# A change to a kernel

A Trainium2 kernel in raw Bass. Each change is traced through the code before it is run; then its result is given, and at the end why.

## The inputs

From the reference program:

~~~python
kernel_name = 'mk_seq_postln_d1_jaxref_r4_5ff5ba'
~~~

The reference program's inputs, by name, type and shape:

~~~text
L0_attn_x: float32 [4, 1024, 512]
L0_attn_wq: float32 [512, 512]
L0_attn_bq: float32 [512]
L0_attn_wk: float32 [512, 512]
L0_attn_bk: float32 [512]
L0_attn_wv: float32 [512, 512]
L0_attn_bv: float32 [512]
L0_attn_wo: float32 [512, 512]
L0_attn_bo: float32 [512]
L0_ffn_gate_w: float32 [8, 512]
L0_ffn_w_gate: float32 [8, 256, 512]
L0_ffn_w_up: float32 [8, 256, 512]
L0_ffn_w_down: float32 [8, 512, 256]
L0_ffn_sh_gate: float32 [512, 512]
L0_ffn_sh_up: float32 [512, 512]
L0_ffn_sh_down: float32 [512, 512]
L0_ffn_se_gate_w: float32 [1, 512]
~~~

## The kernel

This version passes the check below. Parts that the changes do not touch are left out, as marked.

~~~python
from contextlib import ExitStack
import concourse.bass as bass
from concourse import mybir
ALU = mybir.AluOpType
ACT = mybir.ActivationFunctionType
AX = mybir.AxisListType
F32 = mybir.dt.float32
F32R = mybir.dt.float32r
BF16 = mybir.dt.bfloat16
I32 = mybir.dt.int32
U32 = mybir.dt.uint32
P = 128
B, S, D = 4, 1024, 512
HEADS = 16
HD = D // HEADS
C = D // P
HG = P // HD
G = HEADS // HG
HALF = 512
NHALF = S // HALF
KT = S // P
EPS = 1e-5
STEPS = NHALF * KT
PROJ = 4
TILES = KT // NHALF
# ... lines 26 to 32 stand in the diff
PRE_UNTIL = 61
INVERT = (36, 24)
FOLD = 2
FOLD_DVE = 1
NORM_AFTER, SPLIT_W_AFTER = (11, 9), 13
X_AFTER = {(1, 15): (0, 1), (2, 1): (2, 3), (2, 3): (4, 5), (2, 5): (6, 7)}
def folds(loc):
    return loc // FOLD * (FOLD - 1) + max(loc % FOLD, 1)
EXPS_BETWEEN = {3: ((0, 0), (0, 1)), 4: ((0, 2),), 5: ((0, 3), (1, 0), (1, 1)), 6: ((1, 2),), 7: ((1, 3),)}
RING = 2
SIDE_RING = 3
TAIL_RING = 4
def side_plan(with_proj):
    plan = [[] for _ in range(STEPS * SLOTS)]
    room = sorted([*range(PRE_UNTIL), *PRE_TWICE])
    assert len(room) == PRE
# ... lines 49 to 59 stand in the diff
    for slot in plan:
        for i, unit in enumerate(slot):
            place[unit] = count
            slot[i] = (*unit, count)
            if unit[0] in ("pre", "row"):
                count += 1
    return plan, place, count
PLAN, PLACE, SIDE = side_plan(True)
PLAN_LAST, PLACE_LAST, _ = side_plan(False)
assert SIDE % SIDE_RING == 0
def attention(nc, x, xT, wkqT, wvT, woT, bq, bk, bv, bo, x2, passed):
    inv_rows = nc.dram_tensor("inv_rows", (HG, HALF), F32, kind="Internal").ap()
    with ExitStack() as ctx:
        def sb(name, shape, dt=F32):
            return ctx.enter_context(nc.sbuf_tensor(name, shape, dt))
        def sem(name):
            return ctx.enter_context(nc.semaphore(name))
        ident = sb("ident", [P, P])
        ones = sb("ones", [P, HD])
        bkq = sb("bkq", [P, 2, G])
        bv_bc = sb("bv_bc", [P, D])
        bo_bc = sb("bo_bc", [P, D])
        stage = sb("stage", [P, 2, HALF])
        wkq_hi = sb("wkq_hi", [P, 2, C, P], F32R)
        wkq_lo = sb("wkq_lo", [P, 2, C, P], F32R)
        wv_hi = sb("wv_hi", [P, C, D], F32R)
        wv_lo = sb("wv_lo", [P, C, D], F32R)
        acc = sb("acc", [P, HG, HALF])
        wo = acc
        x_hi = sb("x_hi", [P, C, S], F32R)
        x_lo = sb("x_lo", [P, C, S], F32R)
        kq = sb("kq", [P, 4, S], F32R)
        K_LO, K_HI, Q_HI, Q_LO = range(4)
        HI, LO = (K_HI, Q_HI), (K_LO, Q_LO)
        kq_stack = [sb(f"kq_stack{i}", [P, 2, HG, S], F32R) for i in range(2)]
        k_stack, q_stack = [[stack[:, sel] for stack in kq_stack] for sel in range(2)]
        v_sb = sb("v_sb", [P, KT, D])
        probs = sb("probs", [P, 2, HG, HALF])
        ctx_sb = sb("ctx_sb", [P, G, S])
        first_wv = ctx_sb[:, 0:2, :].rearrange("p g (a d) -> p (g a) d", d=D)
        def first_w(n):
            return ctx_sb[:, 2 + n, :].rearrange("p (s c o) -> p s c o", s=2, c=C)
        max_half = sb("max_half", [P, HG * KT, NHALF])
        max_q = sb("max_q", [P, HG * KT])
        max_row = sb("max_row", [HG * TILES, NHALF, P], F32R)
        x_nat = probs[:].rearrange("p a h d -> p (a h) d")
        assert 8 * HALF == KT * D
        res = sb("res", [P, 2, D])
        rsum, rinv = res[:, 0, :], res[:, 1, :]
        sum_few = sb("sum_few", [P, HALF // HD])
        inv_few = sb("inv_few", [P, HALF // HD])
# ... lines 111 to 113 left out
        minus_half = sb("minus_half", [P, 1])
        rstd = sb("rstd", [P, KT, 1])
        minus_mean = sb("minus_mean", [P, KT, 1])
        shift = sb("shift", [P, KT, 1])
        ps_s = ctx.enter_context(nc.psum_tensor("ps_s", [P, RING, HALF], F32))
        ps_ctx = ctx.enter_context(nc.psum_tensor("ps_ctx", [P, HALF], F32))
        ps_sum = ctx.enter_context(nc.psum_tensor("ps_sum", [P, HALF], F32))
        ps_side = ctx.enter_context(nc.psum_tensor("ps_side", [P, TAIL_RING, HALF], F32))
        ps_proj = ps_side[:, SIDE_RING, :]
        const_in = sem("const_in")
        bias_in = sem("bias_in")
        passed_sp = sem("passed_sp")
        const_set = sem("const_set")
        wv_split = sem("wv_split")
        w_in = [sem("w_in0"), sem("w_in1")]
        w_split = sem("w_split")
        x_in = [sem("x_in0"), sem("x_in1")]
        x_split = sem("x_split")
        wv_in = sem("wv_in")
        x_first = [sem(f"x_first{i}") for i in range(4)]
        w_high, x_high, wv_high = sem("w_high"), sem("x_high"), sem("wv_high")
        side_ready = sem("side_ready")
        side_free = sem("side_free")
        proj_ready = sem("proj_ready")
        proj_hi = sem("proj_hi")
        proj_free = sem("proj_free")
        stacked = [sem(f"stacked{h}") for h in range(HG)]
        max_made = sem("max_made")
        row_in = [sem(f"row_in{half}") for half in range(NHALF)]
        scores_ready = sem("scores_ready")
        probs_ready = sem("probs_ready")
        pv_done = sem("pv_done")
        ctx_taken = sem("ctx_taken")
        sum_taken = sem("sum_taken")
        sum_done = sem("sum_done")
        folded = sem("folded")
        folded_dve = sem("folded_dve")
        wo_in = sem("wo_in")
        few_in = sem("few_in")
        inverted = sem("inverted")
        rows_out = sem("rows_out")
        rinv_in = sem("rinv_in")
        ctx_done = sem("ctx_done")
        tail_ready = sem("tail_ready")
        tail_free = sem("tail_free")
        xnat_in = [sem(f"xnat_in{i}") for i in range(KT // 2)]
        xbias = sem("xbias")
        ln_chain = sem("ln_chain")
        aggr_made = sem("aggr_made")
        var_made = sem("var_made")
        rstd_made = sem("rstd_made")
        x2_ready = sem("x2_ready")
        x2_out = [sem(f"x2_out{t}") for t in range(KT)]
        def res_of(t):
            return x_nat[:, t - 2, :] if 2 <= t < 6 else res[:, t % 2, :]
        block = ctx.enter_context(nc.Block())
        BSTEPS = G * STEPS
        HEADS_B = HG * BSTEPS
        SPREAD = 16 * 3
        CONSTS = 16 * 2
        SUMS = BSTEPS // FOLD
        FOLDS = SUMS * (FOLD - 1)
        FOLD_POOL = HG - FOLD_DVE
        TAIL = 2 * KT
        CHUNKS = C * NHALF
        def base_of(m):
            return (m + 1) * SIDE
        def side_in(last, loc, slot):
            g, i = loc // STEPS, loc % STEPS * SLOTS + slot
            if last and g == G - 1:
                return []
            return (PLAN_LAST if last and g == G - 2 else PLAN)[i]
        def places(last, g):
            return PLACE_LAST if last and g == G - 2 else PLACE
        def prologue():
            chunks = [(t, c, None) for t in range(KT) for c in range(C)]
            units = [(0, 0, what) for slot in PLAN for what in slot]
            first = len(chunks) // 4
            yield from chunks[:first]
            done = first
            for i, unit in enumerate(units):
                yield unit
                while done < len(chunks) and (done - first) * len(units) <= i * (len(chunks) - first):
                    yield chunks[done]
                    done += 1
        @block.sync
        def _(sp):
            def load_w(b, n, g):
                for sel in range(2):
                    if g == 1:
                        sp.wait_ge(x_split, b * CHUNKS + 2 * CHUNKS)
                    else:
                        sp.wait_ge(w_split, 2 * n)
                    sp.dma_start(stage[:, sel, :].rearrange("p (c o) -> p c o", c=C), wkqT[g, :, sel]).then_inc(w_in[sel], 16)
            def load_x(b, n, pieces):
                for i in pieces:
                    c, half = i % C, i // C
                    if i < 2:
                        sp.wait_ge(w_split, 2 * n + i + 1)
                    else:
                        sp.wait_ge(x_split, b * CHUNKS + i - 1)
                    sp.sem_inc(passed_sp, 1)
                    sp.dma_start(stage[:, i % 2, :],
                                 xT[bass.ds(b, 1), :, c, half * HALF:(half + 1) * HALF].rearrange(
                                     "a p t -> (a p) t")).then_inc(x_in[i % 2], 16)
            def spread(n, par, m=None, between={}):
                sp.wait_ge(proj_free, PROJ * (n + 1))
# ... lines 221 to 230 left out
            def send_rows(par, half):
                to = q_stack[par][3 * HD:3 * HD + 1, :, half * HALF:(half + 1) * HALF]
                for h in range(HG):
                    sp.dma_start(to[:, h, :].rearrange("a (j q) -> a j q", q=P).bitcast(F32),
                                 max_row[h * TILES:(h + 1) * TILES, half, :].bitcast(F32)).then_inc(row_in[half], 16)
            def row(m, g, half, last):
                sp.wait_ge(side_free, base_of(m) + places(last, g)[("row", half)] + 1)
                send_rows((g + 1) % 2, half)
# ... lines 239 to 253 left out
            def body(b, m, g, last):
                if g:
                    invert((b * G + g) * NHALF - 1)
# ... lines 257 to 259 left out
                invert((b * G + g) * NHALF, g == 0)
# ... lines 261 to 272 left out
                if x_chunks:
                    load_x(b + 1, m + 3, range(4, CHUNKS))
# ... lines 275 to 277 left out
            def tail(b, last=False):
# ... lines 279 to 282 left out
                invert((b + 1) * G * NHALF - 1)
# ... lines 284 to 296 left out
            for i in range(4):
                c, half = i % 2 * 2, i // 2
                sp.dma_start(x_nat[:, 2 * i:2 * i + 2, :],
                             xT[0, :, c:c + 2, half * HALF:(half + 1) * HALF]).then_inc(x_first[i], 16)
                if i == 1:
                    for sel, src in ((0, bk), (1, bq)):
                        sp.dma_start(bkq[:, sel, :], src).then_inc(bias_in, 16)
# ... lines 304 to 322 left out
        def _(pool):
# ... lines 324 to 339 left out
            def split_w(n):
                for sel in range(2):
                    pool.wait_ge(w_in[sel], 16 * (n - 1))
                    pool.sem_inc(passed, 1)
                    split(wkq_hi[:, sel], wkq_lo[:, sel], stage[:, sel, :].rearrange("p (c o) -> p c o", c=C),
                          w_high, 2 * n + sel + 1, w_split)
            def split_x(b, chunks):
                for i in chunks:
                    c, half = i % C, i // C
                    pool.wait_ge(x_in[i % 2], 16 * ((b - 1) * (CHUNKS // 2) + i // 2 + 1))
                    pool.sem_inc(passed, 1)
                    at = (slice(None), c, slice(half * HALF, (half + 1) * HALF))
                    split(x_hi[at], x_lo[at], stage[:, i % 2, :], x_high, b * CHUNKS + i + 1, x_split)
            def projected(n):
                pool.wait_ge(proj_ready, PROJ * (n + 1))
            def normalise(b, g, half):
                k = (b * G + g) * NHALF + half
                out = ctx_sb[:, g, half * HALF:(half + 1) * HALF]
# ... lines 358 to 365 left out
                    if t >= 1:
                        s = t - 1
                        pool.wait_ge(var_made, b * KT + t)
                        nc.gpsimd.tensor_tensor(rstd[:, s, :], var_eps[:, s, :], minus_half[:],
                                                ALU.pow).then_inc(rstd_made, 1)
                        pool.wait_ge(rstd_made, 2 * (b * KT + t) - 1)
                        nc.gpsimd.tensor_tensor(shift[:, s, :], minus_mean[:, s, :], rstd[:, s, :],
                                                ALU.mult).then_inc(rstd_made, 1)
            pool.wait_ge(wv_in, 32)
            projected(0)
            nc.gpsimd.tensor_copy(wkq_hi[:], first_w(1)).then_inc(w_high, 2)
            pool.wait_ge(w_high, 4)
            nc.gpsimd.tensor_tensor(wkq_lo[:], first_w(1), wkq_hi[:].bitcast(F32), ALU.subtract).then_inc(w_split, 2)
            projected(1)
            split_w(2)
            pool.wait_ge(const_in, CONSTS)
            def fold(b, loc):
                i, j = loc // FOLD, loc % FOLD
                for h in range(FOLD_POOL):
                    pool.wait_ge(probs_ready, b * HEADS_B + HG * loc + h + 1)
                    if j == 1 and i and h == 0:
                        pool.wait_ge(sum_done, b * SUMS + i)
                    if j == 1 and i == 0 and h == 0:
                        pool.wait_ge(tail_free, b * TAIL + KT)
                    if j > 1:
                        pool.wait_ge(folded, (b * FOLDS + folds(loc) - 2) * FOLD_POOL + h + 1)
                    nc.gpsimd.tensor_tensor(acc[:, h, :], probs[:, (loc - 1) % 2, h, :] if j == 1 else acc[:, h, :],
                                            probs[:, loc % 2, h, :], ALU.add).then_inc(folded, 1)
            def batch(b, last):
                for loc in range(BSTEPS):
                    g, at = loc // STEPS, loc % STEPS
                    if loc % FOLD:
                        fold(b, loc)
                    if at == NORM_AFTER[1] and g:
                        normalise(b, g - 1, 1)
                    if at == NORM_AFTER[0]:
                        normalise(b, g, 0)
                    if at == SPLIT_W_AFTER and not (last and g > 0):
                        projected(b * G + g + 2)
                        split_w(b * G + g + 3)
                    if (g, at) in X_AFTER and not last:
                        split_x(b + 1, X_AFTER[g, at])
                normalise(b, G - 1, 1)
                add_bo(b)
            with pool.Fori(0, B - 1) as b:
                batch(b, False)
            batch(B - 1, True)
        @block.tensor
        def _(pe):
            def three(out, terms, first, last):
# ... lines 416 to 442 stand in the diff
                    if qh == 0 and j == 0 and half == 0:
                        pe.wait_ge(stacked[h], SPREAD * (m + 2))
                    if not (isinstance(at, int) and at < SIDE_RING):
                        pe.wait_ge(side_free, at - SIDE_RING + 1)
                    nc.tensor.matmul(bank, q_stack[par][0:3 * HD, h, t * P:(t + 1) * P],
                                     k_stack[par][0:3 * HD, h, half * HALF:(half + 1) * HALF],
                                     start=True, stop=True).then_inc(side_ready, 1)
                elif kind == "row":
                    pe.wait_ge(side_free, at - SIDE_RING + 1)
                    pe.wait_ge(max_made, NHALF * (m + 1) + u + 1)
                    nc.tensor.transpose(bank[0:HG * TILES, 0:P], max_q[:, u * HG * TILES:(u + 1) * HG * TILES],
                                        ident[:]).then_inc(side_ready, 1)
            def scores(b, loc, h):
                g, half, kt = loc // STEPS, loc // KT % NHALF, loc % KT
                par = g % 2
                if loc % KT == 0 and h == 0:
                    pe.wait_ge(row_in[half], 16 * HG * (b * G + g + 1))
                if loc * HG + h >= RING:
                    pe.wait_ge(probs_ready, b * HEADS_B + loc * HG + h - RING + 1)
                nc.tensor.matmul(ps_s[:, (loc * HG + h) % RING, :], k_stack[par][0:3 * HD + 1, h, kt * P:(kt + 1) * P],
                                 q_stack[par][0:3 * HD + 1, h, half * HALF:(half + 1) * HALF],
                                 start=True, stop=True).then_inc(scores_ready, 1)
            def weighted(b, loc):
                g, kt = loc // STEPS, loc % KT
                pe.wait_ge(probs_ready, b * HEADS_B + HG * (loc + 1))
                if kt == 0 and loc:
                    pe.wait_ge(ctx_taken, b * G * NHALF + loc // KT)
                for h in range(HG):
                    done = nc.tensor.matmul(ps_ctx[h * HD:(h + 1) * HD, :],
                                            v_sb[:, kt, (g * HG + h) * HD:(g * HG + h + 1) * HD],
                                            probs[:, loc % 2, h, :], start=kt == 0, stop=kt == KT - 1)
                done.then_inc(pv_done, 1)
            def row_sums(b, loc):
                kt = loc % KT
                pe.wait_ge(folded, (b * FOLDS + folds(loc)) * FOLD_POOL)
                if FOLD_DVE:
                    pe.wait_ge(folded_dve, (b * FOLDS + folds(loc)) * FOLD_DVE)
                if kt == FOLD - 1 and loc >= KT:
                    pe.wait_ge(sum_taken, b * G * NHALF + loc // KT)
                for h in range(HG):
                    done = nc.tensor.matmul(ps_sum[h * HD:(h + 1) * HD, :], ones[:], acc[:, h, :],
                                            start=kt == FOLD - 1, stop=kt == KT - 1)
                done.then_inc(sum_done, 1)
            def v_tile(u, t, bank, ring, chunks=range(C)):
                if not (isinstance(u, int) and u < ring) and 0 in chunks:
                    pe.wait_ge(tail_free, u - ring + 1)
                for c in chunks:
                    xh, xl = x_hi[:, c, t * P:(t + 1) * P], x_lo[:, c, t * P:(t + 1) * P]
                    wh, wl = wv_hi[:, c, :], wv_lo[:, c, :]
                    done = three(bank, ((xh, wh), (xl, wh), (xh, wl)), c == 0, c == C - 1)
                if C - 1 in chunks:
                    done.then_inc(tail_ready, 1)
            def o_tile(u, t, bank, parts):
                pe.wait_ge(tail_free, u - TAIL_RING + 1)
                for g in range(G):
                    done = nc.tensor.matmul(bank, ctx_sb[:, g, t * P:(t + 1) * P], parts[g],
                                            start=g == 0, stop=g == G - 1)
                done.then_inc(tail_ready, 1)
            def batch(b, last):
                for loc in range(BSTEPS):
                    g = loc // STEPS
                    for slot in range(SLOTS):
                        if loc + 1 < BSTEPS:
                            scores(b, loc + 1, slot)
                        if loc == 0 and slot < SIDE_RING:
                            pe.wait_ge(tail_free, b * TAIL + KT - (2 - slot if slot < 2 else 0) - (slot < 2))
                        for kind, u, place in side_in(last, loc, slot):
                            side_unit(b, b * G + g, g, kind, u, place)
                        if slot == SLOTS - 1:
                            weighted(b, loc)
                            if loc % FOLD == FOLD - 1:
                                row_sums(b, loc)
            for i in range(2):
                pe.wait_ge(w_split, 2)
            for u in range(PROJ):
                if u >= 2:
# ... lines 519 to 525 stand in the diff
                if what is None:
                    v_tile(t, t, ps_s[:, t % RING, :], RING, [c])
                else:
                    side_unit(-1, -1, -1, *what)
            pe.wait_ge(tail_free, KT)
            for h in range(HG):
                scores(0, 0, h)
            with pe.Fori(0, B - 1) as b:
                batch(b, False)
                pe.wait_ge(side_free, base_of(b * G + G))
                for t in range(KT):
                    v_tile(b * TAIL + KT + t, t, ps_side[:, t % TAIL_RING, :], TAIL_RING)
                pe.wait_ge(wo_in, 16 * (b + 1))
                for t in range(KT):
                    if t % (KT // NHALF) == 0:
                        pe.wait_ge(ctx_done, (b + 1) * G * NHALF - (t == 0))
                    o_tile(b * TAIL + 2 * KT + t, t, ps_side[:, (KT + t) % TAIL_RING, :],
                           [wo[:, g, :] for g in range(G)])
                    if t == 4:
                        for h in range(RING):
                            scores(b + 1, 0, h)
                    if t in (5, 6) and t - 5 + RING < HG:
                        scores(b + 1, 0, t - 5 + RING)
            b = B - 1
            batch(b, True)
            pe.wait_ge(wo_in, 16 * (B + 1))
            for t in range(KT):
                if t % (KT // NHALF) == 0:
                    pe.wait_ge(ctx_done, (b + 1) * G * NHALF - (t == 0))
                o_tile(b * TAIL + KT + t, t, ps_side[:, t % TAIL_RING, :],
                       [stage[:, 0, :], stage[:, 1, :], wo[:, 2, :], wo[:, 3, :]])
        @block.scalar
        def _(act):
            def high(n, u, bank, g):
                sel, half = u // 2, u % 2
                act.wait_ge(proj_ready, PROJ * n + u + 1)
                if not (isinstance(n, int) and n == 0):
                    for s in stacked:
                        act.wait_ge(s, SPREAD * n)
# ... lines 565 to 572 stand in the diff
                    act.wait_ge(pv_done, b * BSTEPS + loc - 1)
                    if h < FOLD_POOL:
                        act.wait_ge(folded, (b * FOLDS + folds(loc - 2) - 1) * FOLD_POOL + h + 1)
                    else:
                        act.wait_ge(folded_dve, (b * FOLDS + folds(loc - 2) - 1) * FOLD_DVE + h - FOLD_POOL + 1)
                else:
                    if h == 0:
                        act.wait_ge(tail_free, b * TAIL + KT // 2 * (loc + 1))
                    if loc == 0:
                        act.wait_ge(x2_out[h + 2], 16 * (b + 1))
                nc.scalar.activation(probs[:, loc % 2, h, :], ps_s[:, (loc * HG + h) % RING, :],
                                     ACT.Exp, scale=HD ** -0.5).then_inc(probs_ready, 1)
            def take(b, loc):
                k = b * G * NHALF + loc // KT
                g, half = loc // STEPS, loc // KT % NHALF
                act.wait_ge(pv_done, b * BSTEPS + loc + 1)
                nc.scalar.activation(ctx_sb[:, g, half * HALF:(half + 1) * HALF], ps_ctx[:],
                                     ACT.Identity).then_inc(ctx_taken, 1)
                act.wait_ge(sum_done, b * SUMS + (loc + 1) // FOLD)
                if loc >= KT:
                    act.wait_ge(few_in, 16 * HG * k)
                else:
                    act.wait_ge(x2_out[6], 16 * (b + 1))
                nc.scalar.activation(rsum, ps_sum[:], ACT.Identity).then_inc(sum_taken, 1)
            def norm(b, t):
                act.wait_ge(rstd_made, 2 * (b * KT + t + 1))
                nc.scalar.activation(res_of(t), res_of(t), ACT.Identity, bias=shift[:, t, :],
                                     scale=rstd[:, t, :]).then_inc(x2_ready, 1)
            def batch(b, last):
                for loc in range(BSTEPS):
                    g = loc // STEPS
                    for slot in range(SLOTS):
                        if 1 <= loc < BSTEPS - 1:
                            exps(b, loc + 1, slot)
                        for kind, u, place in side_in(last, loc, slot):
                            side_unit(b * G + g, g, kind, u, place)
                    if loc % KT == KT - 1:
                        take(b, loc)
            act.wait_ge(x_first[0], 32)
            nc.scalar.activation(wkq_hi[:], first_w(0), ACT.Copy).then_inc(w_high, 2)
            for i in range(CHUNKS):
                c, half = i % C, i // C
                act.wait_ge(x_first[i // 2], 32 if i < 2 else 16)
                nc.scalar.activation(x_hi[:, c, half * HALF:(half + 1) * HALF], x_nat[:, i, :],
                                     ACT.Copy).then_inc(x_high, 1)
            act.wait_ge(bias_in, 32)
            for u in range(PROJ):
                high(0, u, ps_side[:, u % 2, :], 0)
                act.wait_ge(wv_in, 32)
                nc.scalar.activation(wv_hi[:, u, :], first_wv[:, u, :], ACT.Copy).then_inc(wv_high, 1)
# ... lines 623 to 638 left out
        def _(dve):
            def low(n, u, bank, g):
                sel, half = u // 2, slice(u % 2 * HALF, (u % 2 + 1) * HALF)
                dve.wait_ge(proj_hi, n * PROJ + u + 1)
# ... lines 643 to 645 left out
                nc.vector.scalar_tensor_tensor(out=kq[:, LO[sel], half], in0=bank, scalar=bkq[:, sel, g:g + 1],
                                               in1=kq[:, HI[sel], half].bitcast(F32), op0=ALU.add,
                                               op1=ALU.subtract).then_inc(proj_free, 1)
            def side_unit(m, g, kind, u, place):
                at = base_of(m) + place
                bank = ps_side[:, (base_of(g) + place) % SIDE_RING, :]
                if kind == "low":
                    low(m + 2, u, ps_proj, (g + 2) % G)
                elif kind == "pre":
                    dve.wait_ge(side_ready, at + 1)
                    nc.vector.reduce_max(max_half[:, u // 2, u % 2:u % 2 + 1], bank, AX.X).then_inc(side_free, 1)
# ... lines 657 to 662 left out
                elif kind == "row":
# ... lines 664 to 666 left out
                    nc.vector.tensor_copy(max_row[:, u, :], bank[0:HG * TILES, 0:P]).then_inc(side_free, 1)
# ... lines 668 to 672 left out
            def fold(b, loc):
                i, j = loc // FOLD, loc % FOLD
                for h in range(FOLD_POOL, HG):
# ... lines 676 to 678 left out
                    if j == 1 and i == 0 and h == FOLD_POOL:
                        dve.wait_ge(tail_free, b * TAIL + KT)
# ... lines 681 to 684 left out
            def batch(b, last):
                for loc in range(BSTEPS):
                    g = loc // STEPS
                    for slot in range(SLOTS):
                        for kind, u, place in side_in(last, loc, slot):
                            side_unit(b * G + g, g, kind, u, place)
                        if slot == 1 and loc % FOLD:
                            fold(b, loc)
                        for half, at in enumerate(INVERT):
                            k = (b * G + g) * NHALF + half
                            if loc % STEPS * SLOTS + slot == at and (g or half == 0):
                                invert(k if half == 0 else k - NHALF, half == 0 and g == 0)
            def v_tile(u, t, bank):
                dve.wait_ge(tail_ready, u + 1)
                nc.vector.tensor_tensor(v_sb[:, t, :], bank, bv_bc[:], ALU.add).then_inc(tail_free, 1)
            def o_tile(u, b, t, bank):
                k = b * KT + t
                dve.wait_ge(tail_ready, u + 1)
                dve.wait_ge(xbias, k + 1)
                if t >= 6:
                    dve.wait_ge(x2_out[t - 6], 16 * (b + 2))
                if t == 1:
                    dve.wait_ge(ctx_done, (b + 1) * G * NHALF)
                nc.vector.tensor_tensor(res_of(t), bank, x_nat[:, t, :], ALU.add).then_inc(tail_free, 1)
                dve.wait_ge(tail_free, u + 1)
                nc.vector.bn_stats(stats[:, t, :], res_of(t)).then_inc(ln_chain, 1)
                dve.wait_ge(const_in, CONSTS)
                dve.wait_ge(ln_chain, k + 1)
                nc.vector.bn_aggr(mv[:, t, :], stats[:, t, :]).then_inc(aggr_made, 1)
                dve.wait_ge(aggr_made, k + 1)
                nc.vector.tensor_scalar(minus_mean[:, t, :], mv[:, t, 0:1], -1.0, None, ALU.mult)
                nc.vector.tensor_scalar(var_eps[:, t, :], mv[:, t, 1:2], EPS, None, ALU.add).then_inc(var_made, 1)
            dve.wait_ge(w_high, 2)
            nc.vector.tensor_tensor(wkq_lo[:], first_w(0), wkq_hi[:].bitcast(F32), ALU.subtract).then_inc(w_split, 2)
            for i in range(CHUNKS):
                at = (slice(None), i % C, slice(i // C * HALF, (i // C + 1) * HALF))
                dve.wait_ge(x_high, i + 1)
                nc.vector.tensor_tensor(x_lo[at], x_nat[:, i, :], x_hi[at].bitcast(F32),
                                        ALU.subtract).then_inc(x_split, 1)
            dve.wait_ge(bias_in, 32)
            for u in range(PROJ):
                low(0, u, ps_side[:, u % 2, :], 0)
                dve.wait_ge(wv_high, u + 1)
                nc.vector.tensor_tensor(wv_lo[:, u, :], first_wv[:, u, :], wv_hi[:, u, :].bitcast(F32),
                                        ALU.subtract).then_inc(wv_split, 1)
            dve.wait_ge(const_in, CONSTS)
            for t, c, what in prologue():
                if what is None:
                    if c == C - 1:
                        v_tile(t, t, ps_s[:, t % RING, :])
                else:
                    side_unit(-1, -1, *what)
            with dve.Fori(0, B - 1) as b:
                batch(b, False)
                for t in range(KT):
                    v_tile(b * TAIL + KT + t, t, ps_side[:, t % TAIL_RING, :])
                    if t == 2:
                        invert((b + 1) * G * NHALF - 1)
                for t in range(KT):
                    o_tile(b * TAIL + 2 * KT + t, b, t, ps_side[:, (KT + t) % TAIL_RING, :])
            b = B - 1
            batch(b, True)
            invert((b + 1) * G * NHALF - 1)
            for t in range(KT):
                o_tile(b * TAIL + KT + t, b, t, ps_side[:, t % TAIL_RING, :])
TOKENS = B * S
TT = TOKENS // P
E = 8
H = 256
CH = H // P
NT = 2 * TT + E
SLOTS_ALL = NT * P
RW = 16
def static(t, n):
    return isinstance(t, int) and t < n
def in_groups(eng, group):
    last = TT // 4 - 1
    group(0, 0, True, False)
    group(1, 1, False, False)
    with eng.Fori(1, TT // 8 - 1) as j:
        for g in range(2):
            group(2 * j + g, g, False, False)
    group(last - 1, 0, False, False)
    group(last, 1, False, True)
def scores(nc, x2, shared, stage, rw, weights_hi_lo, route, sgate_all, ident):
    with ExitStack() as ctx:
        def sb(name, shape, dt=F32):
            return ctx.enter_context(nc.sbuf_tensor(name, shape, dt))
        def sem(name):
            return ctx.enter_context(nc.semaphore(name))
        rw_raw = sb("rw_raw", [P, C, RW])
        rw_hi = sb("rw_hi", [P, C, RW], F32R)
        rw_lo = sb("rw_lo", [P, C, RW], F32R)
        x_t = sb("x_r", [P, 4, D])
        xT_hi = sb("xT_hi_r", [P, 2, C, 4 * P], F32R)
        xT_lo = sb("xT_lo_r", [P, 2, C, 4 * P], F32R)
        sT = sb("sT", [RW, 2, 4 * P])
        th = sb("th", [P, TT])
        ps_t = ctx.enter_context(nc.psum_tensor("pr_t", [P, 4, D], F32))
        ps_s = ctx.enter_context(nc.psum_tensor("pr_s", [P, 2, 4 * P], F32))
        ps_b = ctx.enter_context(nc.psum_tensor("pr_b", [P, 4, RW], F32))
        st_in = [sem(f"st_in{i}") for i in range(3)]
        st_high = sem("st_high")
        st_split = sem("st_split")
        rw_zero, rw_in, rw_high, rw_split = sem("rw_zero"), sem("rw_in"), sem("rw_high"), sem("rw_split")
        x_in = [sem(f"xr_in{i}") for i in range(4)]
        t_ready, t_hi, t_lo = sem("r_t_ready"), sem("r_t_hi"), sem("r_t_lo")
        sc_ready, sc_taken = sem("sc_ready"), sem("sc_taken")
        passed = sem("passed_s")
        back_ready, sc_done = sem("back_ready"), sem("sc_done")
        th_done, gate_done = sem("th_done"), sem("gate_done")
        block = ctx.enter_context(nc.Block())
        @block.sync
        def _(sp):
            def load_tile(t, s):
                sp.dma_start(x_t[:, s, :], x2[bass.ds(t * P, P), :]).then_inc(x_in[s], 16)
            sp.wait_ge(rw_zero, 1)
# ... lines 802 to 825 left out
        def _(pe):
# ... lines 827 to 835 left out
            def score(q, g):
# ... lines 837 to 840 left out
                for c in range(C):
                    xh, xl = xT_hi[:, g, c, :], xT_lo[:, g, c, :]
                    for i, (w, m) in enumerate(((rw_hi, xh), (rw_lo, xh), (rw_hi, xl))):
# ... lines 844 to 870 left out
        def _(act):
            def high(q, g):
                if not static(q, 2):
                    act.wait_ge(sc_ready, q - 1)
                for s in range(4):
                    act.wait_ge(t_ready, 4 * q + s + 1)
                    nc.scalar.activation(xT_hi[:, g, :, s * P:(s + 1) * P],
                                         ps_t[:, s, :].rearrange("p (c t) -> p c t", c=C), ACT.Copy).then_inc(t_hi, 1)
            def group(q, g, first, last):
                if first:
                    high(q, g)
                if not last:
                    high(q + 1, 1 - g)
# ... lines 884 to 889 left out
        def _(dve):
            def low(q, g):
# ... lines 892 to 907 left out
            def group(q, g, first, last):
                if first:
                    low(q, g)
                if not last:
                    low(q + 1, 1 - g)
# ... lines 913 to 930 left out
def combine_plan():
    steps = []
    for i in range(TT - COVER):
        made = [(COVER + i - 1, False)] if i else []
        if i < COVER:
            made.append((i, True))
        steps.append(made)
    steps.append([(TT - 1, False)])
# ... lines 939 to 942 left out
def feed_forward(nc, x2, sgu_hi, sgu_lo, sd_hi, sd_lo, wgu, wd, base, y, gu_sb, wd_sb, route, sgate_all, weights, pos,
                 tile_expert, ident, out, passed):
    with ExitStack() as ctx:
        def sb(name, shape, dt=F32):
            return ctx.enter_context(nc.sbuf_tensor(name, shape, dt))
        def sem(name):
            return ctx.enter_context(nc.semaphore(name))
        def psum(name, shape):
            return ctx.enter_context(nc.psum_tensor(name, shape, F32))
# ... lines 952 to 1155 left out
        def _(pe):
# ... lines 1157 to 1167 left out
            def three(out, a, b, c, last_c):
                for i, (w, m) in enumerate(((a[0], b[0]), (a[1], b[0]), (a[0], b[1]))):
                    done = nc.tensor.matmul(out, w, m, start=c == 0 and i == 0, stop=c == last_c and i == 2)
                return done
            def up(t):
# ... lines 1173 to 1178 left out
                for k in range(2):
                    for c in range(C):
                        done = three(ps_gu[:, k, :], (xT_hi[:, t % 2, c, :], xT_lo[:, t % 2, c, :]),
# ... lines 1182 to 1193 left out
            def down(t):
# ... lines 1195 to 1200 left out
                for c in range(C):
                    done = three(ps_d[:, t % 2, :], (hT_hi[:, t % 2, c, :], hT_lo[:, t % 2, c, :]),
# ... lines 1203 to 1573 left out
def moe(nc, x2, shg, shu, shd, rw, wgu, wd, out, passed):
    base = nc.dram_tensor("base", (TOKENS, D), F32, kind="Internal").ap()
    y = nc.dram_tensor("y_slots", (SLOTS_ALL, D), F32, kind="Internal").ap()
# ... lines 1577 to 1602 left out
def build(nc, x, xT, wkqT, wvT, woT, bq, bk, bv, bo, shg, shu, shd, rw, wgu, wd, out):
    x2 = nc.dram_tensor("x2", (TOKENS, D), F32, kind="Internal").ap()
# ... lines 1605 to 1607 left out
def kernel(L0_attn_x, L0_attn_wq, L0_attn_bq, L0_attn_wk, L0_attn_bk, L0_attn_wv, L0_attn_bv, L0_attn_wo,
# ... lines 1609 to 1639 left out
    drams = {n: nc.dram_tensor(n, a.shape, F32, kind="ExternalInput").ap() for n, a in arrays.items()}
    out = nc.dram_tensor("out", (TOKENS, D), F32, kind="ExternalOutput").ap()
# ... lines 1642 to 1644 left out
~~~

## The check

Each version is built for the chip and then run in the instruction-level simulator with its race detector on. The run must end, and the outputs must be finite and agree with the reference within bounds. A version can fail by a data race, a semaphore race, a deadlock, NaN or inf, wrong values, a read of memory that it has not written, or a refusal by the build. The simulator fills memory that was never written with NaN and refuses most reads of bytes that still belong to an earlier tile.

## Change 1, to the kernel above

~~~diff
--- before.py
+++ after.py
@@ -26,7 +26,9 @@
 BLOCK_PRE = HG * TILES * NHALF
 PRE = NHALF * BLOCK_PRE
 SLOTS = 4
-PROJ_FROM, PROJ_EVERY, PROJ_UNIT = 2, 3, 14
+PROJ_FROM, PROJ_UNIT = 1, 14
+PROJ_SLOTS = (0, 1, 2, 3, 4, 4, 5, 6, 7, 8, 9, 10)
+UNIT = 3 * C
 LOW_LATER = 2
 ROW_SLOTS = (40, 63)
 PRE_TWICE = (15, 31, 47)
@@ -49,11 +51,11 @@
     for u, slot in enumerate(room):
         plan[slot].append(("pre", u))
     if with_proj:
-        for i in range(PROJ * C):
-            slot = PROJ_FROM + PROJ_UNIT * (i // C) + PROJ_EVERY * (i % C)
+        for i in range(PROJ * UNIT):
+            slot = PROJ_FROM + PROJ_UNIT * (i // UNIT) + PROJ_SLOTS[i % UNIT]
             plan[slot].append(("proj", i))
-            if i % C == C - 1:
-                plan[slot + LOW_LATER].append(("low", i // C))
+            if i % UNIT == UNIT - 1:
+                plan[slot + LOW_LATER].append(("low", i // UNIT))
     for half, slot in enumerate(ROW_SLOTS):
         plan[slot].append(("row", half))
     place, count = {}, 0
@@ -416,27 +418,26 @@
                 for i, (w, m) in enumerate(terms):
                     done = nc.tensor.matmul(out, w, m, start=first and i == 0, stop=last and i == 2)
                 return done
-            def piece(n, u, c, bank):
-                sel, half = u // 2, u % 2
-                wh, wl = wkq_hi[:, sel, c, :], wkq_lo[:, sel, c, :]
-                xh = x_hi[:, c, half * HALF:(half + 1) * HALF]
-                xl = x_lo[:, c, half * HALF:(half + 1) * HALF]
-                done = three(bank, ((wh, xh), (wl, xh), (wh, xl)), c == 0, c == C - 1)
-                if c == C - 1:
+            def product(u, r, bank):
+                sel, half, c = u // 2, u % 2, r // 3
+                w = (wkq_hi, wkq_lo, wkq_hi)[r % 3][:, sel, c, :]
+                xs = (x_hi, x_hi, x_lo)[r % 3][:, c, half * HALF:(half + 1) * HALF]
+                done = nc.tensor.matmul(bank, w, xs, start=r == 0, stop=r == UNIT - 1)
+                if r == UNIT - 1:
                     done.then_inc(proj_ready, 1)
             def side_unit(b, m, g, kind, u, place):
                 at = base_of(m) + place
                 bank = ps_side[:, (base_of(g) + place) % SIDE_RING, :]
                 par = (g + 1) % 2
                 if kind == "proj":
-                    n, i, c = m + 2, u // C, u % C
-                    if i == 0 and c == 0:
+                    n, i, r = m + 2, u // UNIT, u % UNIT
+                    if i == 0 and r == 0:
                         pe.wait_ge(w_split, 2 * n + 2)
-                    if c == 0:
+                    if r == 0:
                         pe.wait_ge(proj_free, PROJ * n + i)
-                    if g == 2 and i < NHALF:
-                        pe.wait_ge(x_split, (b + 1) * CHUNKS + i * C + c + 1)
-                    piece(n, i, c, ps_proj)
+                    if g == 2 and i < NHALF and r % 3 == 0:
+                        pe.wait_ge(x_split, (b + 1) * CHUNKS + i * C + r // 3 + 1)
+                    product(i, r, ps_proj)
                 elif kind == "pre":
                     qh, h, j, half = u // BLOCK_PRE, u // (TILES * NHALF) % HG, u // NHALF % TILES, u % NHALF
                     t = qh * TILES + j
@@ -519,7 +520,8 @@
                     pe.wait_ge(proj_free, u - 1)
                 for c in range(C):
                     pe.wait_ge(x_split, u % 2 * C + c + 1)
-                    piece(0, u, c, ps_side[:, u % 2, :])
+                    for k in range(3):
+                        product(u, 3 * c + k, ps_side[:, u % 2, :])
             pe.wait_ge(wv_split, C)
             pe.wait_ge(const_set, 5)
             for t, c, what in prologue():
@@ -565,8 +567,8 @@
                 nc.scalar.activation(kq[:, HI[sel], half * HALF:(half + 1) * HALF], bank, ACT.Identity,
                                      bias=bkq[:, sel, g:g + 1]).then_inc(proj_hi, 1)
             def side_unit(m, g, kind, u, place):
-                if kind == "proj" and u % C == C - 1:
-                    high(m + 2, u // C, ps_proj, (g + 2) % G)
+                if kind == "proj" and u % UNIT == UNIT - 1:
+                    high(m + 2, u // UNIT, ps_proj, (g + 2) % G)
             def exps(b, loc, h):
                 act.wait_ge(scores_ready, b * HEADS_B + HG * loc + h + 1)
                 if loc >= 2:
~~~

### Trace

1. The diff, hunk by hunk.
 - Constants: `PROJ_FROM` goes 2 to 1, `PROJ_EVERY` goes, `PROJ_SLOTS` (12 entries) and `UNIT = 12` come.
 - `side_plan`: 48 single-matmul "proj" units instead of 16 triples; "low" follows the last of each 12.
 - PE: `piece` becomes `product`; the waits on `w_split`, `proj_free` and `x_split` are re-indexed; bank `ps_proj`, which is `ps_side[:, 3]`.
 - PE prologue: `product(u, 3 * c + k, ...)` into `ps_side[:, u % 2]`.
 - ACT: `high` runs on `u % UNIT == UNIT - 1`.

2. Slots by hand. Before, u=0 ran in slots 2, 5, 8, 11 with low at 13. Now u=0 has 1,2,3,4,5,5,6,7,8,9,10,11, with low at 13. Projection 1 has 15..25, low 27; projection 3 has 43..53, low 55. The last slot is the same and stays below 64. `count` grows only for "pre" and "row", so `SIDE` and the places are unchanged.

3. Is the arithmetic the same? `r // 3` is c, and `r % 3` picks (hi,hi), (lo,hi), (hi,lo), as the old terms did. `start` at r=0 and `stop` at r=11 match the old first and last. The increment of `proj_ready` stays one per projection, at r=11. The other matmuls between the products go to banks 0..2 of `ps_side`, `ps_s`, `ps_ctx` and `ps_sum`. The Trainium skill says that a first matmul clears bits only in its own 2 KiB bank, so the open group in bank 3 survives. The prologue makes the same twelve matmuls in the same order. This closes.

4. Can `proj_free` or `high` go wrong? At r=0, `pe.wait_ge(proj_free, PROJ * n + i)`: for i=1 at slot 15 it needs the low of slot 13, which needs `high` at ACT slot 11 and the PE's r=11 at slot 11. All lie earlier in each queue. The count per n stays 4, so `projected(n)` still finds `PROJ * (n + 1)`.

5. Does an earlier `x_split` wait deadlock? In g=2, chunk 2 is now wanted at slot 6 (step 1), formerly 8. Pool splits (2,3) after its fold at loc=33. That fold needs `probs_ready` for loc 33, whose scores the PE issued in step 32, and `sum_done` 16 of the batch, issued in step 31. Chunk 4 is wanted at slot 15; pool splits it after loc 35, whose scores came in step 34 and whose `sum_done` 17 came in step 33. Chunk 6 is wanted at slot 20, after loc 37's scores in step 36. Chunk 7 at slot 23 is split in the same call as chunk 6. Part of the loading queue's order is not printed, but no printed line makes these need a later PE slot.

6. Moving the first product from slot 1+1 to slot 1: who used bank 3 just before? At the tail of each looped batch, `o_tile(..., ps_side[:, (KT + t) % TAIL_RING, :])` puts t=4,5,6,7 in banks 0,1,2,3. DVE reads tile t in `nc.vector.tensor_tensor(res_of(t), bank, x_nat[:, t, :], ALU.add).then_inc(tail_free, 1)`. After the prologue's 8 and one batch's 8 v tiles and 8 o tiles, `tail_free` is 24 for b=1. So 24 = `b * TAIL + KT` means that tile 7, bank 3, was read.

7. What does the PE wait for at loc=0? The line is `pe.wait_ge(tail_free, b * TAIL + KT - (2 - slot if slot < 2 else 0) - (slot < 2))`. For b=1:
 - slot 0: 24-2-1 = 21, tiles 0..4 read, bank 0 free;
 - slot 1: 24-1-1 = 22, tiles 0..5 read, bank 1 free;
 - slot 2: 24, all read, bank 3 free.
 The old first product in slot 2 stood behind 24. The new r=0, in slot 1, stands behind 22 only. It writes `ps_proj`, bank 3, with `start=True`, while tiles 6 and 7 may be unread.

8. Does another wait in front of r=0 cover tile 7? `w_split` at 2n+2 with n=b*G+2 comes from pool's step 13 of the previous batch's g=3, before the tail. `proj_free` at `PROJ * n` comes from the previous lows, also before it. `side_free` waits of the "pre" units in slots 0 and 1 concern banks 0..2 of earlier units. None depends on DVE's read of tile 7.

9. Do the scores in front of it? `scores(b, 1, 1)` waits for `probs_ready` of 4+1-2+1 = 4 above `b * HEADS_B`, i.e. the exp (0,3). That exp has loc=0: the `tail_free` wait at h=0 asks `KT // 2` = 4, four o tiles; and `x2_out[5]` asks for tile 5's store. Only the exp (1,0) asks `tail_free` for 8 tiles, and it follows (0,3).

10. Does ACT order put (0,3) after `norm` of tile 7? The tail lines of ACT are left out, but `EXPS_BETWEEN` has (0,3) at key 5, and (1,2), (1,3) at 6 and 7. The PE also shows early exps: after o_tile 5 it issues `scores(b + 1, 0, 2)`, which needs exp (0,0) before o_tile 6 exists. Tile 5's store goes back to `norm(5)`, to `rstd_made` 12, to pool's iteration t=6, which waits for `var_made` of 6 tiles. DVE sets that before o_tile 6. So the chain ends at tile 5, and DVE's read of bank 3 for tile 7 has no edge to the new matmul.

11. The two accesses are therefore a PE write to bank 3 and a VectorE read of bank 3 over the same 128 partitions. The skill's PSUM page says that the hardware does not arbitrate such a pair, and that it must be guarded by semaphores per bank and quadrant. The case arises at b=1, 2 and 3; at b=0 `pe.wait_ge(tail_free, KT)` and v tiles in `ps_s` avoid it.

12. Weighing. The arithmetic, the semaphore counts and the slot limits close, and no cycle appears. The one fault is the first product in slot 1 of a batch's first step, admitted two tiles short of the count that frees bank 3. It is missing on every schedule as an order, although the values may often come out right by timing. The forecast is a data race reported on that PSUM bank in the second batch.

Verdict before the run: it fails with a data race (chance of passing: 7 in 100).

### Result

The version failed with a data race.

~~~text
PsumBankConflict: PSUM bank conflict (core 0): PE WRITE(ps_side) and the earlier DVE READ(ps_side) both use PSUM bank 7, partitions 0-31, and nothing orders them: the earlier instruction is DVE instruction #469 and engine PE is only synchronized with DVE instructions through #463.
Prior Instruction I-12728 : DVE TensorTensor wait:S[x2_out1]>=R[DVE_tmp_12709] out=[dt.float32@res_set+512:[[1024, 128], [1, 512]]] in=[dt.float32@ps_side_set+1536:[[2048, 128], [1, 512]], dt.float32@probs_set+3584:[[4096, 128], [1, 512]]] op=AluOpType.add  update:S[tail_free]++1
Current Instruction I-2477 :  PE Matmult wait:S[proj_free]>=R[PE_tmp_2474] out=[dt.float32@ps_side_set+1536:[[2048, 128], [1, 512]]] in=[dt.float32r@x_hi_set:[[4096, 128], [1, 512]], dt.float32r@wkq_hi_set:[[1024, 128], [1, 128]]] start_tensor_calc=True stop_tensor_calc=False tile_size=(128, 128) tile_position=(0, 0) 
~~~

## Trying a fix

Step 7 found it. DVE #469 reads `ps_side_set+1536`, bank 3 of `ps_side` (PSUM bank 7); its `x2_out1` wait marks tile 7. I-2477 is r=0, admitted with DVE known only through #463. Slot 1's `tail_free` wait must ask `b * TAIL + KT`, keeping the new slots.

~~~diff
--- before.py
+++ after.py
@@ -507,5 +507,5 @@
                             scores(b, loc + 1, slot)
                         if loc == 0 and slot < SIDE_RING:
-                            pe.wait_ge(tail_free, b * TAIL + KT - (2 - slot if slot < 2 else 0) - (slot < 2))
+                            pe.wait_ge(tail_free, b * TAIL + KT - (3 if slot == 0 else 0))
                         for kind, u, place in side_in(last, loc, slot):
                             side_unit(b, b * G + g, g, kind, u, place)
~~~

Slot 0 still asks 21 at b=1; slot 1 now asks 24, so tile 7 is read before r=0 writes bank 3. The risk is a cycle, but tile 7's matmuls and `scores(b, 1, 1)` precede this wait in PE order, and DVE's tile 7 needs only `x2_out[1]` and `xbias` besides. Exp (1,0) already asks for 24. Step 5's `x_split` order seems sound. Left-out lines keep some doubt about a hidden second fault. Chance of passing: 88 in 100.

The patched version passed the check.

The run confirms that the patch clears the reported conflict and that no second fault shows in the simulator; it was not run on a chip. It cures the fault and keeps every new product slot. It gives up an overlap: slot 1's "pre" unit needs only 22 at b=1, yet now stands behind 24. A wait for 24 just before r=0 would keep it. The forecast's "needs only" omits DVE queue order: `o_tile` 1's `ctx_done` and `o_tile` 6's `x2_out[0]` come first.

## Why change 1 failed

Before the change, the first product stood in slot 2, behind the wait that counts all eight output tiles as read. The deciding rule is the one on the Trainium skill's PSUM page: TensorE writing and VectorE reading one bank and quadrant together raises an error and can give wrong data. So a run of the failing version on a chip can end that way when the two overlap; this was not run on a chip.

The trace in hindsight. The trace's forecast was right, and steps 6 and 7 decided it. Steps 8 to 10 searched for another edge. Step 10 says "the chain ends at tile 5" with ACT's tail and part of Pool's `add_bo` left out. The message likely bears it out: `o_tile` prints five DVE instructions per tile, so, counted back from tile 7's add at #469, #463 is likely tile 5's `var_made` instruction. Step 5 also leans on left-out loading lines; the patched version leaves the product slots alone, and its run ended, which settles the deadlock doubt in the simulator.

To carry over. When a unit moves to an earlier slot, compare the semaphore count awaited in that slot with the count that frees its own PSUM bank; staggered waits may release banks one by one in ring order. If the count falls short, another chain of waits from the last read of that bank to the unit would serve as well.
